# A change to a kernel

A Trainium2 kernel in raw Bass for eight cores. Each change is traced through the code before it is run; then its result is given, and at the end why.

## The inputs

From the reference program:

~~~python
kernel_name = 'mk_xattn_ffn_d2_seqx_r8_0dd54a'
~~~

The reference program's inputs, by name, type and shape, before any split over the cores:

~~~text
x: float32 [8, 256, 256]
ctx_2048: float32 [8, 64, 256]
L0_xattn_ln_w: float32 [256]
L0_xattn_ln_b: float32 [256]
L0_xattn_wq: float32 [2048, 256]
L0_xattn_wq_scale: float32 []
L0_xattn_q_in_scale: float32 [256]
L0_xattn_wqx: float32 [2048, 256]
L0_xattn_wqx_scale: float32 []
L0_xattn_qx_in_scale: float32 [256]
L0_xattn_wk: float32 [1024, 256]
L0_xattn_wk_scale: float32 []
L0_xattn_k_in_scale: float32 [256]
L0_xattn_wv: float32 [1024, 256]
L0_xattn_wv_scale: float32 []
L0_xattn_v_in_scale: float32 [256]
L0_xattn_w_kv_x: float32 [2048, 256]
L0_xattn_qln_w: float32 [128]
L0_xattn_qln_b: float32 [128]
L0_xattn_kln_w: float32 [128]
L0_xattn_kln_b: float32 [128]
L0_xattn_qxln_w: float32 [128]
L0_xattn_qxln_b: float32 [128]
L0_xattn_kxln_w: float32 [128]
L0_xattn_kxln_b: float32 [128]
L0_xattn_wproj: float32 [256, 4096]
L0_xattn_proj_w_scale: float32 []
L0_xattn_proj_in_scale: float32 []
L0_xattn_proj_smooth: float32 [4096]
L0_ffn_expert_bias: float32 [8]
L0_ffn_gate_w: float32 [8, 256]
L0_ffn_w1: float32 [8, 128, 256]
L0_ffn_w2: float32 [8, 256, 128]
L0_ffn_w3: float32 [8, 128, 256]
L0_ffn_sw1: float32 [128, 256]
L0_ffn_sw2: float32 [256, 128]
L0_ffn_sw3: float32 [128, 256]
L1_xattn_wq: float32 [256, 256]
L1_xattn_bq: float32 [256]
L1_xattn_wkv: float32 [512, 256]
L1_xattn_bkv: float32 [512]
L1_xattn_wp: float32 [256, 256]
L1_xattn_bp: float32 [256]
L1_ffn_select_weight: float32 [8, 256, 8]
L1_ffn_select_mean_diff: float32 [8, 256]
L1_ffn_imp_center: float32 [8]
L1_ffn_imp_slope: float32 [8]
L1_ffn_lora_update: float32 [8, 256, 8]
L1_ffn_lora_degen: float32 [8, 256, 8]
L1_ffn_bias_w: float32 [8, 256]
L1_ffn_debias_w: float32 [8, 256]
~~~

## The kernel

This version passes the check below. Parts that the changes do not touch are left out, as marked.

~~~python
import concourse.bass as bass
from concourse import mybir
from contextlib import ExitStack
import numpy as np
F32 = mybir.dt.float32
F32R = mybir.dt.float32r
BF16 = mybir.dt.bfloat16
F16 = mybir.dt.float16
U16 = mybir.dt.uint16
U32 = mybir.dt.uint32
ALU = mybir.AluOpType
ACT = mybir.ActivationFunctionType
AX = mybir.AxisListType
CORES = 8
B, S, SC, D, HD = 1, 256, 64, 256, 128
G, NH = 8, 16
KT = D // 128
TT = S // 128
# ... lines 19 to 21 left out
HEAD_SCALE = 1.0 / float(np.sqrt(HD))
Q_IN, QX_IN, K_IN, V_IN = range(4)
PARAMS = KT * 6 + 6 + 8 + 2 * NH
FP8_SHIFT = 2.0 ** 8
FP8_TOP = FP8_MAX / FP8_SHIFT
# ... lines 27 to 30 left out
    def tick(self, instruction):
        self.count += 1
        return instruction.then_inc(self.semaphore, 1)
    def settle(self):
        self.engine.wait_ge(self.semaphore, self.count)
# ... lines 36 to 46 left out
def attention_layer0(nc, sem, sb, early_sb, ps, P, work, w_q, xs_parts, x, ctxT, x1, x1_ready, ident, minus_half,
# ... lines 48 to 51 left out
    KINDS = (K_IN, Q_IN, QX_IN, V_IN)
    K_BANKS, CK_BANK, V_BANK, CV_BANKS = ((2, 3), (6, 7)), 4, 5, (5, 4)
    CHUNK = 512
# ... lines 55 to 57 left out
    vin = params[:, 0:KT * 6].rearrange("p (t n) -> p t n", t=KT)
    sca, vec, smooth = (params[:, first:first + n] for first, n in ((KT * 6, 6), (KT * 6 + 6, 8), (KT * 6 + 14, 2 * NH)))
    inv_smooth = sb("inv_smooth", [128, 2 * NH])
    inv_in = sb("inv_in", [128, 4, KT])
    in_scale = sb("in_scale", [128, 4, KT])
    in_affine = sb("in_affine", [128, 4, KT, 2])
    out_scale = sb("out_scale", [128, 1])
    q_affine = sb("q_affine", [128, 2, 2])
# ... lines 66 to 69 left out
    xs_hi, xs_lo = xs_parts[:, 0], xs_parts[:, 1]
# ... lines 71 to 96 left out
    w_kv = early_sb("w_kv", [128, 2, 2, KT, CHUNK], F32R)
    w_kvx = early_sb("w_kvx", [128, 2, 2, KT, CHUNK])
    z = early_sb("z", [128, TT, D])
    y_in = early_sb("y_in", [128, 4, KT * S], BF16)
    clipped_in = early_sb("clipped_in", [128, 2, KT * S], F16)
    xq = early_sb("xq", [128, 2, KT, S], F16)
    k_stats = early_sb("k_stats", [128, 2, TT, HALF_G, 3])
    k_var = early_sb("k_var", [128, 2, TT, HALF_G])
    k_norm = early_sb("k_norm", [128, TT, NG])
    kx_stats = early_sb("kx_stats", [2 * SC, HALF_G, 3])
    kx_norm = early_sb("kx_norm", [2 * SC, CHUNK])
    ps_q, ps_s = ps[:, 0:2], ps[:, 2:4]
    ps_pxT = ps[:, 4, 0:128]
    ps_pT = ps[:, 5].rearrange("p (k s) -> p k s", k=TT)
    ps_o = [(ps[:, own, 0:S], ps[:, cross, at:at + S]) for own, cross, at in (*[(6, 6, S)] * PAIR, (0, 1, 0), (6, 1, 0))]
    ps_out = ps[:, 7].rearrange("p (t d) -> p t d", t=TT)
    ps_zT = [ps[:, b, 0:S] for b in (5, 4)]
    ps_kx = ps[0:2 * SC, CK_BANK]
    def semaphores(names):
        return [sem("a0_" + name) for name in names.split()]
    (params_in, ctx_in, w_kx_in, w_vx_in, w_k0_in, w_k1_in, w_v0_in, w_v1_in, w_out_in, x_in, consts_ready,
     scales_ready, exp_warmed, blocks_zeroed) = semaphores(
# ... lines 119 to 126 stand in the diff
                                      "kT0_ready kT1_ready v_done v0_ready v1_ready")
    (kx_done, kx_var_ready, kx_rstd_ready, kx_shift_ready, kx_norm_ready, kxT_done, kxT_ready,
     vx_ready) = semaphores("kx_done kx_var_ready kx_rstd_ready kx_shift_ready kx_norm_ready kxT_done kxT_ready "
                            "vx_ready")
    (q_raw_ready, q_var_ready, q_rstd_ready, q_shift_ready, q_norm0_ready, q_norm1_ready, qT_done) = semaphores(
        "q_raw_ready q_var_ready q_rstd_ready q_shift_ready q_norm0_ready q_norm1_ready qT_done")
    (scores_done, top_ready, exp_ready, p_ready, pT_done, pT_ready, pv_done, y_ready, cat_ready,
     out_done, pxT_ready, y_cross_ready) = semaphores(
         "scores_done top_ready exp_ready p_ready pT_done pT_ready pv_done y_ready cat_ready out_done pxT_ready "
         "y_cross_ready")
    dve_order, pool_order = semaphores("dve_order pool_order")
    def head(i):
        return 0 <= i < NH
    def scored(step):
        return {-2: 0, -1: -1}.get(step, step + 1)
    def group_at(step, ahead):
        g, odd = divmod(step + ahead, 2)
        return g if not odd and 0 <= g < G else None
    def raws_done(g):
        return TT * g
    def context_in(which, loaded):
        for half in range(2):
            nc.sync.dma_start(w_kvx[:, which, half].rearrange("p t n -> p (t n)"), P["w_kvx"][which, half]
                              ).then_inc(loaded, 16)
# ... lines 151 to 156 stand in the diff
        context_in(1, w_vx_in)
    def gpsimd(pool, beside):
        pool_ticks = Ticks(pool, pool_order)
        tick, settle = pool_ticks.tick, pool_ticks.settle
        def keys_or_values_in(which, half, loaded):
            nc.gpsimd.dma_start(w_kv[:, which, half].rearrange("p t n -> p (t n)"), P["w_kv"][which, half]
                                ).then_inc(loaded, 16)
        def queries_in(g):
            nc.gpsimd.dma_start(w_q[:, g].rearrange("p t n -> p (t n)"), P["w_q"][g]).then_inc(w_q_in[g], 16)
        def output_in():
            nc.gpsimd.dma_start(w_out[:].rearrange("p c n -> p (c n)"), P["w_out"]).then_inc(w_out_in, 16)
        def power(var, out, var_ready, value, ready):
            pool.wait_ge(var_ready, value)
            rows, columns = out.shape
            nc.gpsimd.tensor_tensor(out, var, minus_half[0:rows, 0:columns], ALU.pow).then_inc(ready, 1)
        def keys_power(half):
            power(k_var[:, half].rearrange("p t g -> p (t g)"), k_rstd[:, half].rearrange("p t g -> p (t g)"),
                  k_var_ready, half + 1, k_rstd_ready)
        def queries_power(g):
            wait(pool, q_norm0_ready, g)
            power(q_var[:].rearrange("p t j -> p (t j)"), q_rstd[:].rearrange("p t j -> p (t j)"),
                  q_var_ready, g + 1, q_rstd_ready)
        def queries_normalised(g):
            pool.wait_ge(q_shift_ready, g + 1)
            wait(pool, qT_done, 2 * g)
            for j in range(4):
                cols = slice(j * HD, (j + 1) * HD)
                last = nc.gpsimd.tensor_scalar(q_norm[:, 0, cols], q_raw[:, g % 2, 0, cols], q_rstd[:, 0, j:j + 1],
                                               q_shift[:, j:j + 1], ALU.mult, ALU.add)
# ... lines 186 to 188 left out
        keys_or_values_in(0, 0, w_k0_in)
# ... lines 190 to 193 left out
        keys_or_values_in(0, 1, w_k1_in)
        nc.gpsimd.memset(vx[:], 0.0).then_inc(blocks_zeroed, 1)
        pool.wait_ge(consts_ready, 2)
        power(mv[:, :, 1], rstd[:], x_var_ready, 1, x_rstd_ready)
        keys_or_values_in(1, 0, w_v0_in)
        keys_or_values_in(1, 1, w_v1_in)
        for g in range(1, 4):
            queries_in(g)
        keys_power(0)
        queries_power(0)
        power(kx_var[:], kx_rstd[:], kx_var_ready, 1, kx_rstd_ready)
        queries_in(4)
        output_in()
        keys_power(1)
        for g in range(5, G):
            queries_in(g)
        for n in STEPS:
            if (g := group_at(n, 4)) is not None:
                queries_power(g)
            if (g := group_at(n, 4)) is not None:
                queries_normalised(g)
            beside(n)
    def scalar(act):
# ... lines 217 to 223 stand in the diff
        def input_high(i):
            act.wait_ge(xq_ready, i + 1)
            for kt in range(KT if i else 1):
                last = nc.scalar.activation(xs_hi[:, KINDS[i], kt, :], xq[:, i % 2, kt, :], ACT.Copy,
                                            scale=in_scale[:, KINDS[i], kt:kt + 1])
            last.then_inc(xs_hi_ready, 1)
        def context_normalised():
            act.wait_ge(kx_shift_ready, 1)
            act.wait_ge(kx_rstd_ready, 1)
            for j in range(HALF_G):
                cols = slice(j * HD, (j + 1) * HD)
                last = nc.scalar.activation(kx_norm[:, cols], ps_kx[:, cols], ACT.Identity, scale=kx_rstd[:, j:j + 1],
                                            bias=kx_shift[:, j:j + 1])
            last.then_inc(kx_norm_ready, 1)
        def context_values_out(c):
            act.wait_ge(vx_done, c + 1)
            act.wait_ge(blocks_zeroed, 1)
            for t in range(TT):
                keys = slice(t * SC, (t + 1) * SC)
                last = nc.scalar.activation(vx[keys, t, c * CHUNK:(c + 1) * CHUNK], ps[keys, CV_BANKS[c]], ACT.Copy)
            last.then_inc(vx_ready, 1)
        def keys_normalised(half):
            act.wait_ge(k_shift_ready, half + 1)
            for j in range(HALF_G):
                at = half * CHUNK + j * HD
                last = nc.scalar.activation(k_norm[:, 0, at:at + HD], ps[:, K_BANKS[half][0], j * HD:(j + 1) * HD],
                                            ACT.Identity, scale=k_rstd[:, half, 0, j:j + 1],
                                            bias=k_shift[:, half, j:j + 1])
            last.then_inc(k_norm0_ready, 1)
        def keys_out(half):
            act.wait_ge(kT_done, 2 * half + 1)
            first = half * HALF_G
            nc.scalar.activation(kT[:, first:first + 2].rearrange("p g s -> p (g s)"), ps[:, K_BANKS[half][0]],
                                 ACT.Identity, scale=vec[:, 2:3], bias=vec[:, 3:4]).then_inc(kT0_ready, 1)
        def values_out(half):
            act.wait_ge(v_done, 2 * half + 1)
            nc.scalar.activation(v[:, 0, half * CHUNK:(half + 1) * CHUNK], ps[:, V_BANK], ACT.Copy
                                 ).then_inc(v0_ready, 1)
        def first_queries_normalised():
            act.wait_ge(q_shift_ready, 1)
            for j in range(4):
                cols = slice(j * HD, (j + 1) * HD)
# ... lines 266 to 271 stand in the diff
                                 bias=q_affine[:, 0, 1:2]).then_inc(qT_ready, 1)
        def queries_raw(g):
            for t in range(TT):
                act.wait_ge(q_done, TT * g + t + 1)
                wait(act, (q_norm0_ready, q_norm1_ready)[t], g - 1)
                nc.scalar.activation(q_raw[:, g % 2, t, :], ps_q[:, t, :], ACT.Copy).then_inc(q_raw_ready, 1)
        def queries_out(g):
            for kind in range(2):
                act.wait_ge(qT_done, 2 * g + kind + 1)
                wait(act, scores_done, TT * (2 * g - 2))
                nc.scalar.activation(qT[:, g % 2, kind, :], ps_q[:, kind, :], ACT.Identity,
                                     scale=q_affine[:, kind, 0:1], bias=q_affine[:, kind, 1:2]).then_inc(qT_ready, 1)
        def exponential(i, t):
            s = i % 2
            act.wait_ge(top_ready, TT * i + t + 1)
            nc.scalar.activation(p[:, s, t], ps_s[:, t, 0:S], ACT.Exp, bias=top[:, s, t, 0:1],
                                 accum_out=total[:, s, t, 0:1])
            nc.scalar.activation(px[:, s, t], ps_s[:, t, S:S + SC], ACT.Exp, bias=top[:, s, t, 1:2],
                                 accum_out=total[:, s, t, 1:2]).then_inc(exp_ready, 1)
        def exponentials(i):
            wait(act, pT_done, i - 1)
# ... lines 293 to 297 left out
            nc.scalar.activation(pT[:, i % 2], ps_pT, ACT.Copy)
            nc.scalar.activation(pxT[:, i % 2], ps_pxT, ACT.Copy).then_inc(pT_ready, 1)
        def pair_probabilities_out(i):
            act.wait_ge(pT_done, i + 1)
            wait(act, pv_done, i - 1)
            nc.scalar.activation(pT[:, i % 2], ps_pT, ACT.Copy).then_inc(pT_ready, 1)
        def over_smooth(i):
            act.wait_ge(pv_done, i + 1)
            wait(act, cat_ready, i - 1)
            for part in range(2):
                c = part * NH + i
                last = nc.scalar.activation(y[:, i % 2, part * S:(part + 1) * S], ps_o[i][part], ACT.Copy,
                                            scale=inv_smooth[:, c:c + 1])
            last.then_inc(y_ready, 1)
        def pair_over_smooth(i):
            act.wait_ge(pv_done, i + 1)
            wait(act, cat_ready, i - 1)
            for j in range(TT):
                rows = slice(j * 128, (j + 1) * 128)
                last = nc.scalar.activation(y[:, i % 2, rows], ps_o[i][0][:, rows], ACT.Copy,
                                            scale=inv_smooth[:, PAIR + j:PAIR + j + 1])
# ... lines 319 to 329 stand in the diff
        input_high(2)
        input_scaled(3)
        input_high(3)
        keys_normalised(0)
        first_queries_normalised()
        values_out(0)
        context_normalised()
        keys_out(0)
        first_queries_out()
        for n in STEPS:
            if n == -2:
                exponentials(0)
                values_out(1)
                keys_normalised(1)
                queries_raw(1)
                keys_out(1)
                context_values_out(0)
            if n == -1:
                queries_raw(2)
                context_values_out(1)
            if (g := group_at(n, 5)) is not None and n >= 0:
# ... lines 351 to 355 left out
            if head(n - 1):
                over_smooth(n - 1)
            if head(n):
                probabilities_out(n)
        exponential(PAIR + 1, 0)
        pair_probabilities_out(PAIR)
        exponential(PAIR + 1, 1)
        over_smooth(PAIR - 1)
        pair_over_smooth(PAIR)
        pair_probabilities_out(PAIR + 1)
        pair_over_smooth(PAIR + 1)
    def vector(dve, beside):
        ticks = Ticks(dve, dve_order)
        tick, settle = ticks.tick, ticks.settle
        def input_parameters():
            for kind in range(4):
                tick(nc.vector.tensor_scalar(inv_in[:, kind, :], vin[:, :, 2 + kind], FP8_SHIFT, None, ALU.mult))
            settle()
            tick(nc.vector.reciprocal(inv_in[:], inv_in[:]))
            settle()
# ... lines 376 to 395 stand in the diff
            settle()
            for t in range(TT):
                tick(nc.vector.bn_aggr(mv[:, t, :], stats[:, t, :]))
            settle()
            nc.vector.tensor_scalar(mv[:, :, 1], mv[:, :, 1], 1.0 + EPS, EPS * EPS, ALU.mult, ALU.add
                                    ).then_inc(x_var_ready, 1)
        def normalised():
            dve.wait_ge(x_rstd_ready, 1)
            for t in range(TT):
                last = nc.vector.tensor_scalar(z[:, t, :], x[:, t, :], mv[:, t, 0:1], rstd[:, t:t + 1],
                                               ALU.subtract, ALU.mult)
            last.then_inc(z_ready, 1)
        def fp8_rounded(values, clipped, out):
            tick(nc.vector.tensor_scalar(clipped, values, FP8_TOP, -FP8_TOP, ALU.min, ALU.max))
            settle()
# ... lines 411 to 427 stand in the diff
            fp8_rounded(y_in[:, i], clipped_in[:, i % 2], xq[:, i % 2].rearrange("p k s -> p (k s)")
                        ).then_inc(xq_ready, 1)
# ... lines 430 to 436 stand in the diff
                    in1=xs_hi[:, KINDS[i], kt, :].bitcast(F32), op0=ALU.mult, op1=ALU.subtract)
            last.then_inc(xs_ready, 1)
        def pair_statistics(stats, src):
            tick(nc.vector.bn_stats(stats.rearrange("p a n -> p (a n)"), src.rearrange("p (a f) -> p f a", a=2)))
        def variances(var, stats, ready):
            settle()
            nc.vector.tensor_scalar(var, stats, 1.0 / HD, EPS, ALU.mult, ALU.add).then_inc(ready, 1)
        def key_statistics(half, t):
            dve.wait_ge(k_done, 2 * half + t + 1)
            for j in range(0, HALF_G, 2):
                pair_statistics(k_stats[:, half, t, j:j + 2], ps[:, K_BANKS[half][t], j * HD:(j + 2) * HD])
        def key_variances(half):
            variances(k_var[:, half].rearrange("p t g -> p (t g)"),
                      k_stats[:, half].rearrange("p t g n -> p (t g) n")[:, :, 2], k_var_ready)
        def key_shifts(half):
            dve.wait_ge(k_rstd_ready, half + 1)
            nc.vector.scalar_tensor_tensor(out=k_shift[:, half], in0=k_stats[:, half, 0, :, 1], scalar=-1.0,
                                           in1=k_rstd[:, half, 0], op0=ALU.mult, op1=ALU.mult
                                           ).then_inc(k_shift_ready, 1)
        def keys_normalised(half):
            for j in range(HALF_G):
                at = half * CHUNK + j * HD
                last = nc.vector.tensor_scalar(k_norm[:, 1, at:at + HD], ps[:, K_BANKS[half][1], j * HD:(j + 1) * HD],
# ... lines 460 to 462 left out
        def keys_out(half):
            dve.wait_ge(kT_done, 2 * half + 2)
            first = half * HALF_G + 2
            nc.vector.tensor_scalar(kT[:, first:first + 2].rearrange("p g s -> p (g s)"), ps[:, K_BANKS[half][1]],
                                    vec[:, 2:3], vec[:, 3:4], ALU.mult, ALU.add).then_inc(kT1_ready, 1)
# ... lines 468 to 471 left out
            dve.wait_ge(kx_done, 1)
            for j in range(0, HALF_G, 2):
                pair_statistics(kx_stats[:, j:j + 2], ps_kx[:, j * HD:(j + 2) * HD])
            variances(kx_var[:], kx_stats[:, :, 2], kx_var_ready)
        def context_shifts():
            dve.wait_ge(kx_rstd_ready, 1)
            nc.vector.scalar_tensor_tensor(out=kx_shift[:], in0=kx_stats[:, :, 1], scalar=-1.0, in1=kx_rstd[:],
                                           op0=ALU.mult, op1=ALU.mult).then_inc(kx_shift_ready, 1)
        def context_keys_out():
            dve.wait_ge(kxT_done, 1)
            nc.vector.tensor_scalar(kxT[:].rearrange("p g a s -> p (g a s)"), ps[:, CK_BANK], vec[:, 6:7], vec[:, 7:8],
                                    ALU.mult, ALU.add).then_inc(kxT_ready, 1)
        def first_query_statistics(t):
            dve.wait_ge(q_done, t + 1)
            for j in range(0, 4, 2):
                pair_statistics(q_stats[:, t, j:j + 2], ps_q[:, t, j * HD:(j + 2) * HD])
        def first_queries_normalised():
            for j in range(4):
                cols = slice(j * HD, (j + 1) * HD)
                last = nc.vector.tensor_scalar(q_norm[:, 1, cols], ps_q[:, 1, cols], q_stats[:, 1, j, 1:2],
# ... lines 492 to 497 stand in the diff
        def query_statistics(g):
            for t in range(TT):
                dve.wait_ge(q_raw_ready, raws_done(g - 1) + t + 1)
                wait(dve, q_norm1_ready, g)
                for j in range(0, 4, 2):
                    pair_statistics(q_stats[:, t, j:j + 2], q_raw[:, g % 2, t, j * HD:(j + 2) * HD])
        def query_variances():
            variances(q_var[:], q_stats[:, :, :, 2], q_var_ready)
        def query_shifts(g):
            dve.wait_ge(q_rstd_ready, g + 1)
            wait(dve, q_norm0_ready, g)
            nc.vector.scalar_tensor_tensor(out=q_shift[:], in0=q_stats[:, 0, :, 1], scalar=-1.0, in1=q_rstd[:, 0, :],
                                           op0=ALU.mult, op1=ALU.mult).then_inc(q_shift_ready, 1)
        def queries_normalised(g):
            wait(dve, qT_done, 2 * g)
            for j in range(4):
                cols = slice(j * HD, (j + 1) * HD)
                last = nc.vector.tensor_scalar(q_norm[:, 1, cols], q_raw[:, g % 2, 1, cols], q_stats[:, 1, j, 1:2],
                                               q_rstd[:, 1, j:j + 1], ALU.subtract, ALU.mult)
            last.then_inc(q_norm1_ready, 1)
# ... lines 518 to 538 left out
        def pair_cross_over_smooth(i):
            dve.wait_ge(pv_done, i + 1)
            dve.wait_ge(cat_ready, i - 1)
            for j in range(TT):
                rows, c = slice(j * 128, (j + 1) * 128), NH + PAIR + j
                last = nc.vector.tensor_scalar(y[:, i % 2, S + j * 128:S + (j + 1) * 128], ps_o[i][1][:, rows],
                                               inv_smooth[:, c:c + 1], None, ALU.mult)
            last.then_inc(y_cross_ready, 1)
        def output_rounded(i):
            s = i % 2
            dve.wait_ge(y_ready, i + 1)
            wait(dve, y_cross_ready, i - PAIR + 1)
            wait(dve, out_done, i - CAT_SLOTS + 1)
            fp8_rounded(y[:, s], clipped[:, s], cat[:, i % CAT_SLOTS].rearrange("p i s -> p (i s)")
                        ).then_inc(cat_ready, 1)
        def result(t):
            dve.wait_ge(out_done, PAIR + t + 1)
            nc.vector.scalar_tensor_tensor(out=x1[:, t], in0=ps_out[:, t], scalar=out_scale[:, 0:1], in1=x[:, t],
                                           op0=ALU.mult, op1=ALU.add).then_inc(x1_ready, 1)
        dve.wait_ge(x_in, 16)
        statistics(x)
# ... lines 560 to 566 stand in the diff
        input_rounded(1)
        input_low(0)
        input_rounded(2)
        input_low(1)
        key_statistics(0, 0)
        input_low(2)
# ... lines 573 to 578 stand in the diff
        first_query_statistics(1)
        query_variances()
        keys_normalised(0)
        context_statistics()
        query_shifts(0)
        first_queries_normalised()
        context_shifts()
        keys_out(0)
        first_queries_out()
        values_out(0)
        context_keys_out()
        for t in range(TT):
            key_statistics(1, t)
        key_variances(1)
        for n in STEPS:
            if head(scored(n)):
                tops(scored(n))
            if (g := group_at(n, 4)) is not None and g != 1:
                query_variances()
            if n == -2:
# ... lines 599 to 614 left out
            if (g := group_at(n, 4)) is not None and g != 1:
                query_shifts(g)
                queries_normalised(g)
            beside(n)
        tops(PAIR + 1)
        pair_cross_out(PAIR)
        output_rounded(PAIR - 2)
        probability(PAIR + 1, 0)
        beside(PAIR)
        probability(PAIR + 1, 1)
        pair_cross_over_smooth(PAIR)
        output_rounded(PAIR - 1)
        output_rounded(PAIR)
        pair_cross_out(PAIR + 1)
        def second_pair_scaled():
            pair_cross_over_smooth(PAIR + 1)
        def second_pair_rounded():
            output_rounded(PAIR + 1)
        return result, second_pair_scaled, second_pair_rounded
    def tensor(pe, beside):
        def rows_transposed():
            pe.wait_ge(consts_ready, 2)
            keep_busy(nc, ps[:, 0], ident, 11)
            pe.wait_ge(z_ready, 1)
            for t in range(TT):
                for kt in range(KT):
                    last = nc.tensor.transpose(ps_zT[kt][:, t * 128:(t + 1) * 128], z[:, t, kt * 128:(kt + 1) * 128],
                                               ident[:])
            last.then_inc(zT_done, 1)
        def linear(out, kind, t, w, done):
            rows = slice(t * 128, (t + 1) * 128)
            for kt in range(KT):
                for n, part in enumerate((xs_hi, xs_lo)):
                    last = nc.tensor.matmul(out, part[:, kind, kt, rows], w[:, kt], start=kt + n == 0,
# ... lines 649 to 654 stand in the diff
            pe.wait_ge(y_in_ready, len(KINDS))
            for kt in range(KT):
                for c in range(2):
                    last = nc.tensor.matmul(ps[c * SC:(c + 1) * SC, CK_BANK], ctxT[:, kt, 0],
                                            w_kvx[:, 0, c, kt], start=kt == 0, stop=kt == KT - 1,
                                            skip_group_check=True)
            last.then_inc(kx_done, 1)
        def context_keys_transposed():
            pe.wait_ge(kx_norm_ready, 1)
            for j in range(HALF_G):
                last = nc.tensor.transpose(ps[:, CK_BANK, j * 2 * SC:(j + 1) * 2 * SC],
                                           kx_norm[:, j * HD:(j + 1) * HD], ident[:])
            last.then_inc(kxT_done, 1)
        def context_values(c):
            pe.wait_ge((v1_ready, kxT_ready)[c], (2, 1)[c])
            pe.wait_ge(w_vx_in, 32)
            for kt in range(KT):
# ... lines 672 to 682 stand in the diff
            for i in range(2):
                for gg in range(2):
                    for t in range(TT):
                        g = half * HALF_G + 2 * i + gg
                        last = nc.tensor.transpose(ps[:, K_BANKS[half][i], gg * S + t * 128:gg * S + (t + 1) * 128],
                                                   k_norm[:, t, g * HD:(g + 1) * HD], ident[:])
                last.then_inc(kT_done, 1)
        def values(t, half):
            pe.wait_ge((w_v0_in, w_v1_in)[half], 16)
            pe.wait_ge(xs_ready, KINDS.index(V_IN) + 1)
            if t:
                pe.wait_ge(v0_ready, half + 1)
            elif half:
                pe.wait_ge(v1_ready, half)
            linear(ps[:, V_BANK], V_IN, t, w_kv[:, 1, half], v_done)
        def queries(g):
            pe.wait_ge(w_q_in[g], 16)
            wait(pe, q_raw_ready, raws_done(g - 1))
            wait(pe, qT_ready, 2 if g == 1 else 2 * g - 2)
            places = [(n, t) for t in range(TT) for n in range(2)]
            for n, t in places if g else sorted(places):
                kind, cols = (Q_IN, QX_IN)[n], slice(n * 2 * HD, (n + 1) * 2 * HD)
                pe.wait_ge(xs_ready, KINDS.index(kind) + 1)
                linear(ps_q[:, t, cols], kind, t, w_q[:, g, :, cols], q_done if n else None)
        def queries_transposed(g):
# ... lines 708 to 711 left out
            for kind in range(2):
                for h in range(2):
                    for t in range(TT):
                        col = (2 * kind + h) * HD
                        last = nc.tensor.transpose(ps_q[:, kind, h * S + t * 128:h * S + (t + 1) * 128],
# ... lines 717 to 759 left out
                                        stop=True)
            last.then_inc(pv_done, 1)
        def projected(i):
            pe.wait_ge(cat_ready, i + 1)
            if i == 0:
                pe.wait_ge(w_out_in, 16)
            for part in range(2):
                for t in range(TT):
                    last = nc.tensor.matmul(ps_out[:, t, :], cat[:, i % CAT_SLOTS, part, t * 128:(t + 1) * 128],
                                            w_out[:, part * NH + i, :], start=i + part + t == 0, stop=False,
                                            skip_group_check=True)
            last.then_inc(out_done, 1)
        def pair_projected(i):
            t = i - PAIR
            pe.wait_ge(cat_ready, i + 1)
            wait(pe, x1_ready, t)
            for part in range(2):
                for j in range(TT):
                    last = nc.tensor.matmul(ps_out[:, t, :], cat[:, i % CAT_SLOTS, part, j * 128:(j + 1) * 128],
                                            w_out[:, part * NH + PAIR + j, :], start=False,
                                            stop=part + j == TT, skip_group_check=True)
# ... lines 781 to 789 stand in the diff
        queries_transposed(0)
        values(1, 0)
        context_keys_transposed()
        for n in STEPS:
            if n == -2:
                scores(0)
                values(0, 1)
                queries(1)
                values(1, 1)
                keys_transposed(1)
                context_values(0)
                queries(2)
                context_values(1)
            if n >= 0 and head(scored(n)):
                scores(scored(n))
            if head(n - 1):
                values_weighted(n - 1)
            if head(n):
                probabilities_transposed(n)
            if head(n - PROJECTED_LATER):
                projected(n - PROJECTED_LATER)
# ... lines 811 to 830 left out
def row_tile_layers(nc, sem, sb, ps, P, work, w_q, xs_parts, ctx2T, x1, x1_ready, ident, minus_half, freed, freed_at,
# ... lines 832 to 841 left out
    HALF = D // OT * SC // DH
# ... lines 843 to 885 left out
    half = sb("half", [128, TT, NE])
# ... lines 887 to 896 left out
    w_kv = sb("w_kv", [128, KT, 2 * D])
# ... lines 898 to 945 left out
    def semaphores(prefix, names):
        return [sem(prefix + name) for name in names.split()]
    (moe_in, a1_in, f1_in, consts_ready, padding_made, masks_made, w_whole_ready, diag_ready, own_ready, kk_done, kk_ready, vv_done,
     wT_done, wT_ready, scales_done, wp_scale_ready, bq_over_ready, k_blocks_ready, v_blocks_ready,
     late_order) = semaphores(
        "late_", "moe_in a1_in f1_in consts_ready padding_made masks_made w_whole_ready diag_ready own_ready kk_done kk_ready vv_done "
        "wT_done wT_ready scales_done wp_scale_ready bq_over_ready k_blocks_ready v_blocks_ready order")
    (m_var_ready, m_rstd_ready, z_ready, zT_done, zT_ready, logits_done, m_exp_ready, chosen_ready, up_high_in,
     up_low_ready, zT_high_ready, zT_low_ready, up_done, th_ready,
     h_ready, hT_done, hT_ready, down_done, x2_ready) = semaphores(
        "m_", "var_ready rstd_ready z_ready zT_done zT_ready logits_done exp_ready chosen_ready up_high_in "
        "up_low_ready zT_high_ready zT_low_ready up_done th_ready "
        "h_ready hT_done hT_ready down_done x2_ready")
    (a_var_ready, a_rstd_ready, inv_ready, inv_diag_ready, whole_ready, wholeT_done, xT_ready, q_done, qT_ready, scores_done, shifted_ready,
     a_exp_ready, pT_done, pT_ready, pT_beside_ready, o_done, o_whole_ready, oT_done, oqT_ready, out_done, biased_ready,
     x3_ready) = semaphores(
        "a1_", "var_ready rstd_ready inv_ready inv_diag_ready whole_ready wholeT_done xT_ready q_done qT_ready scores_done shifted_ready "
        "exp_ready pT_done pT_ready pT_beside_ready o_done o_whole_ready oT_done oqT_ready out_done biased_ready x3_ready")
    (f_var_ready, f_rstd_ready, rows_ready, rowsT_done, rowsT_ready, zz_ready, dots_done, norm_ready, sq_ready,
     arg_ready, f_exp_ready, f_chosen_ready, cT_done, cT_ready, back_done, twice_ready, result_ready) = semaphores(
# ... lines 966 to 981 left out
    def sync(sp):
        def by_rows(name):
            return P[name].rearrange("(t p) n -> p t n", p=128)
        sp.wait_ge(freed, freed_at)
        for dst, src in ((gate_w[:], by_rows("gate_w")), (gate_b[:], P["gate_b"].partition_broadcast(128))):
            sp.dma_start(dst, src).then_inc(moe_in, 16)
        for dst, src in ((w_raw[:, 0], by_rows("a1_wq")), (w_raw[:, 1], by_rows("a1_wp")), (w_kv[:], by_rows("a1_wkv")),
# ... lines 989 to 991 left out
            sp.dma_start(dst, src).then_inc(a1_in, 16)
        for dst, src in ((w_f[:], by_rows("f1_w")), (debias[:], by_rows("f1_debias")),
                         (center[:], P["f1_center"].partition_broadcast(128)),
                         (slope[:], P["f1_slope"].partition_broadcast(128))):
            sp.dma_start(dst, src).then_inc(f1_in, 16)
        for dst, src in ((up[:].rearrange("p e t n -> p (e t n)"), P["up"]),
                         (down[:].rearrange("p e n -> p (e n)"), P["down"])):
            sp.dma_start(dst, src).then_inc(moe_in, 16)
        sp.wait_ge(padding_made, 1)
        sp.dma_start(back[0:BACK], P["f1_back"]).then_inc(f1_in, 16)
        for t in range(TT):
            sp.wait_ge(result_ready, t + 1)
            sp.dma_start(out.rearrange("(p t) d -> p t d", p=128)[:, t], scaled[:, t]).then_inc(out_stored, 16)
        sp.wait_ge(out_stored, 16 * TT)
    def gpsimd(pool):
# ... lines 1007 to 1041 left out
        def biased(t):
            pool.wait_ge(x2_ready, t + 1)
            pool.wait_ge(a1_in, A1_IN)
            nc.gpsimd.tensor_tensor(x2_biased[:, t], x2[:, t], bp_rows[:], ALU.add).then_inc(biased_ready, 1)
        def twice_kept(t):
            pool.wait_ge(rows_ready, TT)
            nc.gpsimd.tensor_tensor(twice[:, t], x3[:, t], rows[:, t], ALU.add).then_inc(twice_ready, 1)
# ... lines 1049 to 1071 left out
    def scalar(act):
# ... lines 1073 to 1086 left out
        def rows_out(t):
            act.wait_ge(zT_done, t + 1)
# ... lines 1089 to 1119 left out
        def exponentials(t, ot):
            act.wait_ge(shifted_ready, OT * t + ot + 1)
            part = p[:, t, ot * HALF:(ot + 1) * HALF]
            nc.scalar.activation(part, part, ACT.Exp, scale=x_soft[:, t:t + 1]).then_inc(a_exp_ready, 1)
# ... lines 1124 to 1188 left out
    def vector(dve):
        ticks = Ticks(dve, late_order)
        tick, settle = ticks.tick, ticks.settle
        def weights_whole(w):
# ... lines 1193 to 1200 left out
            for i in range(OT):
                last = nc.vector.tensor_scalar(w_raw[:, w, i], w_raw[:, w, i], w_inv[:, w, i:i + 1], NEAREST, ALU.mult,
                                               ALU.add)
# ... lines 1204 to 1224 left out
        def value_blocks():
            dve.wait_ge(vv_done, 1)
            tick(nc.vector.tensor_tensor(values[:], ps[:, VV_BANK, 0:D], bv_rows[:], ALU.add))
# ... lines 1228 to 1244 left out
        def variance_ready(layer, t, ready):
            settle()
            nc.vector.tensor_scalar(mv[:, layer, t, 1:2], mv[:, layer, t, 1:2], EPS, None, ALU.add).then_inc(ready, 1)
# ... lines 1248 to 1262 left out
        def router_scores(t):
            dve.wait_ge(m_exp_ready, t + 1)
            tick(nc.vector.tensor_scalar(score[:, t], score[:, t], 1.0, None, ALU.add))
# ... lines 1266 to 1268 left out
            tick(nc.vector.tensor_tensor(choice[:, t], score[:, t], gate_b[:], ALU.add))
# ... lines 1270 to 1276 left out
        def expert_weights(t):
# ... lines 1278 to 1280 left out
            tick(nc.vector.scalar_tensor_tensor(out=chosen[:, t], in0=number[:], scalar=best_no[:, t, 1:2],
                                                in1=chosen[:, t], op0=ALU.is_equal, op1=ALU.add))
# ... lines 1283 to 1288 left out
        def hidden(u):
            t, e, s = unit(u)
            dve.wait_ge(th_ready, u + 1)
            tick(nc.vector.scalar_tensor_tensor(out=gated[:, s], in0=th[:, s], scalar=1.0, in1=ps[:, up_bank(u), 0:HID],
                                                op0=ALU.add, op1=ALU.mult))
# ... lines 1294 to 1298 left out
        def experts_added(t):
            dve.wait_ge(down_done, NE * (t + 1))
            nc.vector.tensor_tensor(x2[:, t], ps[:, SUM_BANKS[t], 0:D], x1[:, t], ALU.add).then_inc(x2_ready, 1)
# ... lines 1302 to 1307 left out
        def rows_whole(t):
# ... lines 1309 to 1318 left out
            nc.vector.tensor_scalar(centered[:, t], centered[:, t], x_step[:, t:t + 1], NEAREST, ALU.mult, ALU.add
# ... lines 1320 to 1334 left out
        def output_whole(t):
# ... lines 1336 to 1349 left out
            nc.vector.tensor_scalar(o[:, t], o[:, t], o_inv[:, t:t + 1], NEAREST, ALU.mult, ALU.add
# ... lines 1351 to 1356 left out
        def attention_added(t):
            dve.wait_ge(biased_ready, t + 1)
            settle()
            nc.vector.tensor_tensor(x3[:, t], scaled[:, t], x2_biased[:, t], ALU.add).then_inc(x3_ready, 1)
# ... lines 1361 to 1374 left out
        def gate_arguments():
            dve.wait_ge(zz_ready, TT)
            dve.wait_ge(dots_done, TT)
            nc.vector.scalar_tensor_tensor(out=norm[:], in0=products[:, :, NS:NS + N], scalar=-2.0,
                                           in1=spread(zz[:], [128, TT, N]), op0=ALU.mult, op1=ALU.add
# ... lines 1380 to 1386 left out
            tick(nc.vector.tensor_reduce(f_score[:], sq[:].rearrange("p t (n s) -> p t n s", s=SEL), AX.X, ALU.add))
# ... lines 1388 to 1391 left out
        def adapter_chosen():
            dve.wait_ge(f_exp_ready, 1)
            tick(nc.vector.tensor_scalar(f_score[:], f_score[:], 1.0, None, ALU.add))
# ... lines 1395 to 1431 left out
        def beside(step):
            if step in UP_LOW_STEPS:
                i = UP_LOW_STEPS.index(step)
                up_lows(i, i + 1)
            if step in WHOLE_STEPS:
                weights_whole(WHOLE_STEPS.index(step))
# ... lines 1438 to 1441 left out
        def layers(first_layers_result, second_pair_scaled, second_pair_rounded):
# ... lines 1443 to 1445 left out
            normalised(0, 0, x1, z, m_rstd_ready, z_ready)
# ... lines 1447 to 1453 left out
            for u in range(UNITS):
# ... lines 1455 to 1457 left out
                if u == 1:
                    normalised(0, 1, x1, z, m_rstd_ready, z_ready)
# ... lines 1460 to 1496 left out
    def tensor(pe):
# ... lines 1498 to 1503 left out
        def context_keys():
            pe.wait_ge(a1_in, A1_IN)
            for ot in range(OT):
                for kt in range(KT):
                    last = nc.tensor.matmul(ps[:, KK_BANK, ot * SC:(ot + 1) * SC],
                                            w_kv[:, kt, ot * 128:(ot + 1) * 128], ctx2T[:, kt, 0], start=kt == 0,
                                            stop=kt == KT - 1)
            last.then_inc(kk_done, 1)
        def context_values():
            for kt in range(KT):
                last = nc.tensor.matmul(ps[:, VV_BANK, 0:D], ctx2T[:, kt].rearrange("p a s -> p (a s)"),
                                        w_kv[:, kt, D:2 * D], start=kt == 0, stop=kt == KT - 1)
# ... lines 1516 to 1534 left out
        def rows_transposed(t):
            pe.wait_ge(z_ready, t + 1)
            wait(pe, m_exp_ready, t)
            tile_transposed(bank(0), z[:, t], zT_done)
# ... lines 1539 to 1543 left out
        def expert_up(u):
# ... lines 1545 to 1553 left out
            for kt in range(KT):
                for n, (rows_part, up_part) in enumerate(parts):
# ... lines 1556 to 1719 left out
def megakernel(nc, P, out):
    sem = nc.alloc_semaphore
    out_stored = sem("out_stored")
    with nc.cleanup_on_exit(), ExitStack() as kept:
# ... lines 1724 to 1730 left out
        ps = kept.enter_context(nc.psum_tensor("ps", [128, 8, 512], F32))
# ... lines 1732 to 1748 left out
        def _(sp):
            attention0.sync(sp)
            late.sync(sp)
# ... lines 1752 to 1771 left out
def kernel(**inputs):
# ... lines 1773 to 1787 left out
    laid = {
        "w_q": by_partitions(np.concatenate([a0(n).T.reshape(D, G, 2 * HD) for n in ("wq", "wqx")], axis=2)
                             ).transpose(2, 0, 1, 3).reshape(G, 128, -1),
        "w_kv": np.stack([by_chunks(a0(n).T) for n in ("wk", "wv")]),
# ... lines 1792 to 1824 left out
    P = {name[3:]: nc.dram_tensor(name, a.shape, F32, kind="ExternalInput").ap() for name, a in cores[0].items()}
    out = nc.dram_tensor("out", (B, S, D), F32, kind="ExternalOutput").ap()
# ... lines 1827 to 1829 left out
~~~

## The check

Each version is built for the chip and then run in the instruction-level simulator with its race detector on. The run must end, and the outputs must be finite and agree with the reference within bounds. A version can fail by a data race, a semaphore race, a deadlock, NaN or inf, wrong values, a read of memory that it has not written, or a refusal by the build. The simulator fills memory that was never written with NaN and refuses most reads of bytes that still belong to an earlier tile.

## Change 1, to the kernel above

~~~diff
--- before.py
+++ after.py
@@ -119,8 +119,8 @@
         "params_in ctx_in w_kx_in w_vx_in w_k0_in w_k1_in w_v0_in w_v1_in w_out_in x_in consts_ready scales_ready "
         "exp_warmed blocks_zeroed")
     w_q_in = [sem(f"a0_w_q{g}_in") for g in range(G)]
-    (x_var_ready, x_rstd_ready, z_ready, zT_done, affine_ready, y_in_ready, y_half_ready, xq_ready, xs_hi_ready,
-     xs_ready) = semaphores("x_var_ready x_rstd_ready z_ready zT_done affine_ready y_in_ready y_half_ready xq_ready xs_hi_ready "
+    (x_var_ready, x_rstd_ready, z_ready, zT_done, in_params_ready, y_in_ready, first_half_ready, xq_ready, xs_hi_ready,
+     xs_ready) = semaphores("x_var_ready x_rstd_ready z_ready zT_done in_params_ready y_in_ready first_half_ready xq_ready xs_hi_ready "
                             "xs_ready")
     (k_done, k_var_ready, k_rstd_ready, k_shift_ready, k_norm0_ready, k_norm1_ready, kT_done, kT0_ready, kT1_ready, v_done,
      v0_ready, v1_ready) = semaphores("k_done k_var_ready k_rstd_ready k_shift_ready k_norm0_ready k_norm1_ready kT_done "
@@ -151,6 +151,7 @@
     def sync(sp):
         sp.dma_start(x[:], P["x"][0].rearrange("(p t) d -> p t d", p=128)).then_inc(x_in, 16)
         sp.dma_start(params[:], P["params"]).then_inc(params_in, 16)
+        sp.wait_ge(x_in, 16)
         sp.dma_start(ctxT[:].rearrange("p t a s -> p (t a s)"), P["ctxT"]).then_inc(ctx_in, 16)
         context_in(0, w_kx_in)
         sp.wait_ge(w_v0_in, 16)
@@ -217,7 +218,7 @@
         def input_scaled(i):
             for kt in range(KT if i else 1):
                 if kt:
-                    act.wait_ge(y_half_ready, 1)
+                    act.wait_ge(first_half_ready, 1)
                 last = nc.scalar.activation(y_in[:, i, kt * S:(kt + 1) * S], ps_zT[kt], ACT.Identity,
                                             scale=in_affine[:, KINDS[i], kt, 0:1], bias=in_affine[:, KINDS[i], kt, 1:2])
             last.then_inc(y_in_ready, 1)
@@ -266,6 +267,7 @@
                 last = nc.scalar.activation(q_norm[:, 0, cols], ps_q[:, 0, cols], ACT.Identity,
                                             scale=q_rstd[:, 0, j:j + 1], bias=q_shift[:, j:j + 1])
             last.then_inc(q_norm0_ready, 1)
+            act.wait_ge(scales_ready, 1)
         def first_queries_out():
             act.wait_ge(qT_done, 1)
             nc.scalar.activation(qT[:, 0, 0, :], ps_q[:, 0, :], ACT.Identity, scale=q_affine[:, 0, 0:1],
@@ -319,11 +321,11 @@
             last.then_inc(y_ready, 1)
         act.wait_ge(consts_ready, 1)
         nc.scalar.activation(exp_warm[:], minus_half[:, 0:1], ACT.Exp).then_inc(exp_warmed, 1)
-        act.wait_ge(affine_ready, 1)
+        act.wait_ge(in_params_ready, 1)
         act.wait_ge(zT_done, 1)
         input_scaled(0)
         input_scaled(1)
-        act.wait_ge(scales_ready, 1)
+        act.wait_ge(in_params_ready, 2)
         input_high(0)
         input_scaled(2)
         input_high(1)
@@ -376,20 +378,21 @@
             for i, kind in enumerate(KINDS):
                 last = nc.vector.tensor_tensor(in_affine[:, kind], vin[:, :, 0:2],
                                                spread(inv_in[:, kind], [128, KT, 2]), ALU.mult)
-            last.then_inc(affine_ready, 1)
+            last.then_inc(in_params_ready, 1)
+        def input_scales():
+            for kind in range(4):
+                last = nc.vector.tensor_scalar(in_scale[:, kind, :], vin[:, :, 2 + kind], sca[:, kind:kind + 1],
+                                               FP8_SHIFT, ALU.mult, ALU.mult)
+            last.then_inc(in_params_ready, 1)
         def parameters():
-            for kind in range(4):
-                tick(nc.vector.tensor_scalar(in_scale[:, kind, :], vin[:, :, 2 + kind], sca[:, kind:kind + 1], FP8_SHIFT,
-                                             ALU.mult, ALU.mult))
             tick(nc.vector.tensor_scalar(inv_smooth[:], smooth, FP8_SHIFT, None, ALU.mult))
             tick(nc.vector.tensor_scalar(out_scale[:], sca[:, 4:5], sca[:, 5:6], FP8_SHIFT, ALU.mult, ALU.mult))
             settle()
             tick(nc.vector.reciprocal(inv_smooth[:], inv_smooth[:]))
-            for kind in range(2):
-                tick(nc.vector.tensor_scalar(q_affine[:, kind, :], vec[:, 4 * kind:4 * kind + 2], HEAD_SCALE, None,
-                                             ALU.mult))
-            settle()
-            nc.vector.tensor_copy(in_scale[:, 0, 0:1], in_scale[:, 0, 0:1]).then_inc(scales_ready, 1)
+            tick(nc.vector.tensor_scalar(q_affine[:, 0, :], vec[:, 0:2], HEAD_SCALE, None, ALU.mult))
+            settle()
+            nc.vector.tensor_scalar(q_affine[:, 1, :], vec[:, 4:6], HEAD_SCALE, None, ALU.mult
+                                    ).then_inc(scales_ready, 1)
         def statistics(src):
             for t in range(TT):
                 tick(nc.vector.bn_stats(stats[:, t, :], src[:, t, :]))
@@ -411,17 +414,18 @@
             return nc.vector.tensor_scalar(out.bitcast(U16), clipped.bitcast(U16), FP8_TIES, FP8_TIES, ALU.add,
                                            ALU.subtract)
         def first_input_scaled():
-            dve.wait_ge(affine_ready, 1)
+            dve.wait_ge(in_params_ready, 1)
             dve.wait_ge(zT_done, 1)
             kind, kt = KINDS[0], 1
             nc.vector.tensor_scalar(y_in[:, 0, kt * S:(kt + 1) * S], ps_zT[kt], in_affine[:, kind, kt, 0:1],
-                                    in_affine[:, kind, kt, 1:2], ALU.mult, ALU.add).then_inc(y_half_ready, 1)
-            dve.wait_ge(y_half_ready, 1)
+                                    in_affine[:, kind, kt, 1:2], ALU.mult, ALU.add).then_inc(first_half_ready, 1)
+            dve.wait_ge(first_half_ready, 1)
         def first_input_high():
             dve.wait_ge(xq_ready, 1)
+            dve.wait_ge(in_params_ready, 2)
             kind, kt = KINDS[0], 1
-            tick(nc.vector.tensor_scalar(xs_hi[:, kind, kt, :], xq[:, 0, kt, :], in_scale[:, kind, kt:kt + 1], None,
-                                         ALU.mult))
+            nc.vector.tensor_scalar(xs_hi[:, kind, kt, :], xq[:, 0, kt, :], in_scale[:, kind, kt:kt + 1], None,
+                                    ALU.mult).then_inc(first_half_ready, 1)
         def input_rounded(i):
             dve.wait_ge(y_in_ready, i + 1)
             wait(dve, xs_ready, i - 1)
@@ -430,7 +434,7 @@
         def input_low(i):
             dve.wait_ge(xs_hi_ready, i + 1)
             if i == 0:
-                settle()
+                dve.wait_ge(first_half_ready, 2)
             for kt in range(KT):
                 last = nc.vector.scalar_tensor_tensor(
                     out=xs_lo[:, KINDS[i], kt, :], in0=xq[:, i % 2, kt, :], scalar=in_scale[:, KINDS[i], kt:kt + 1],
@@ -492,6 +496,7 @@
                                                q_rstd[:, 1, j:j + 1], ALU.subtract, ALU.mult)
             last.then_inc(q_norm1_ready, 1)
         def first_queries_out():
+            dve.wait_ge(scales_ready, 1)
             dve.wait_ge(qT_done, 2)
             nc.vector.tensor_scalar(qT[:, 0, 1, :], ps_q[:, 1, :], q_affine[:, 1, 0:1], q_affine[:, 1, 1:2], ALU.mult,
                                     ALU.add).then_inc(qT_ready, 1)
@@ -560,7 +565,7 @@
         dve.wait_ge(params_in, 16)
         input_parameters()
         normalised()
-        parameters()
+        input_scales()
         first_input_scaled()
         input_rounded(0)
         first_input_high()
@@ -573,6 +578,7 @@
         input_rounded(3)
         key_statistics(0, 1)
         key_variances(0)
+        parameters()
         first_query_statistics(0)
         input_low(3)
         key_shifts(0)
@@ -649,6 +655,18 @@
                                             stop=kt + n == KT)
             if done:
                 last.then_inc(done, 1)
+        def first_keys():
+            pe.wait_ge(w_k0_in, 16)
+            pe.wait_ge(xs_hi_ready, 1)
+            pe.wait_ge(first_half_ready, 2)
+            for t in range(TT):
+                for n, part in enumerate((xs_hi, xs_lo)):
+                    if n:
+                        pe.wait_ge(xs_ready, 1)
+                    for kt in range(KT):
+                        last = nc.tensor.matmul(ps[:, K_BANKS[0][t]], part[:, K_IN, kt, t * 128:(t + 1) * 128],
+                                                w_kv[:, 0, 0, kt], start=kt + n == 0, stop=kt + n == KT)
+                last.then_inc(k_done, 1)
         def context_keys():
             pe.wait_ge(ctx_in, 16)
             pe.wait_ge(w_kx_in, 32)
@@ -672,11 +690,10 @@
                 last = nc.tensor.matmul(ps[:, CV_BANKS[c]], ctxT[:, kt].rearrange("p a s -> p (a s)"),
                                         w_kvx[:, 1, c, kt], start=kt == 0, stop=kt == KT - 1)
             last.then_inc(vx_done, 1)
-        def keys(half):
-            pe.wait_ge((w_k0_in, w_k1_in)[half], 16)
-            pe.wait_ge(xs_ready, KINDS.index(K_IN) + 1)
-            for t in range(TT):
-                linear(ps[:, K_BANKS[half][t]], K_IN, t, w_kv[:, 0, half], k_done)
+        def second_keys():
+            pe.wait_ge(w_k1_in, 16)
+            for t in range(TT):
+                linear(ps[:, K_BANKS[1][t]], K_IN, t, w_kv[:, 0, 1], k_done)
         def keys_transposed(half):
             pe.wait_ge(k_norm0_ready, half + 1)
             pe.wait_ge(k_norm1_ready, half + 1)
@@ -781,9 +798,9 @@
             last.then_inc(out_done, 1)
         rows_transposed()
         keep_busy(nc, ps[:, 0], ident, 13)
-        keys(0)
+        first_keys()
         queries(0)
-        keys(1)
+        second_keys()
         context_keys()
         values(0, 0)
         keys_transposed(0)
~~~

### Trace

1. The hunks in order.
   - Semaphore names: `affine_ready` becomes `in_params_ready`, and `y_half_ready` becomes `first_half_ready`.
   - `sync`: adds `sp.wait_ge(x_in, 16)` before the `ctxT` load.
   - ACT `input_scaled`: takes the new name for its half wait.
   - ACT `first_queries_normalised`: ends with `act.wait_ge(scales_ready, 1)`.
   - ACT main line: waits `in_params_ready` at 1 and then 2; its `scales_ready` wait before `input_high(0)` goes.
   - DVE: new `input_scales` writes `in_scale`; `parameters` keeps `inv_smooth`, `out_scale`, `q_affine`.
   - DVE `first_input_scaled`, `first_input_high`, `input_low(0)`: `first_half_ready` counts 1 and 2; a tick and a settle go.
   - DVE `first_queries_out`: waits `scales_ready`.
   - DVE main line: `input_scales()` takes the old place and `parameters()` moves after `key_variances(0)`.
   - PE: `first_keys` and `second_keys` replace `keys`; banks 2, 3 and 6, 7.

2. Names. The left-hand tuple and the string both hold ten names in the same order: x_var, x_rstd, z, zT, in_params, y_in, first_half, xq, xs_hi, xs. The printed uses of the old names are all replaced, and both calls of `keys` are replaced. This closes.

3. `sync`. The load of `x`, issued two lines earlier by the same queue, increments `x_in` by 16. The wait needs nothing else, and no other DMA shown increments `x_in`. It only delays `ctxT` and the `w_kvx` load. `context_keys` still waits `ctx_in` 16 and `w_kx_in` 32. No cycle.

4. `in_params_ready`: can a wait be met by the wrong increment? Increment 1 sits on the last `in_affine` `tensor_tensor`; increment 2 on the last of four `in_scale` `tensor_scalar`s. Both come from VectorE, which the Trainium skill (PSUM page) calls a strict FIFO queue, with engine-attached updates firing on completion. Value 1 therefore means `in_affine`, and value 2 adds `in_scale`. ACT waits 1 before `input_scaled(0)` and 2 before `input_high(0)`; nothing clears the semaphore. DVE waits 1 in `first_input_scaled` and 2 in `first_input_high`. Distinct values come from one ordered source, so this closes.

5. `in_scale` readers. The VectorE page warns that the pipeline DRAIN does not make a same-engine read of a fresh scalar safe, so each DVE read needs a wait. `first_input_high` uses `in_scale[:, kind, kt:kt + 1]` as a pointer scalar, directly after `dve.wait_ge(in_params_ready, 2)`. `input_low(0..3)` read it later on the same queue, so that wait covers them. ACT's `input_high(0..3)` stand after its own wait for 2. The input `sca`/`vin` comes from `params`, ordered by `dve.wait_ge(params_in, 16)` before `input_parameters`. All readers are covered.

6. `first_half_ready`. The first increment is on the DVE write of `y_in[:, 0, 256:512]`, and DVE itself waits for 1. The second is on `xs_hi[:, 2, 1, :]`. ACT's wait in `input_scaled(1)` at kt 1 is for 1; it keeps ACT off bank 4 while DVE reads it. A count already at 2 also satisfies it truthfully, because DVE waited for 1 before going on. `input_low(0)` waits 2 and then reads both halves of `xs_hi`: kt 0 through `xs_hi_ready` 1 from ACT, kt 1 through this count. The removed tick and settle are replaced.

7. Did the removed settle cover anything else? In `input_rounded(0)`, `fp8_rounded` settles its clip before rounding, and the rounding's `xq_ready` is waited by `first_input_high`. `Ticks.count` moves only with ticks, so dropping both the call to `tick` and its increment keeps the count equal to the increments. A settle later cannot wait for a missing tick.

8. `parameters`, moved. Ticks: `inv_smooth` scaled, `out_scale`; settle; reciprocal, `q_affine[:, 0]`; settle; then `q_affine[:, 1]` with `scales_ready` +1. The reciprocal reads settled data, and the final increment follows completion of all earlier writes. `vec[:, 0:2]` and `vec[:, 4:6]` equal the old `4 * kind` slices for kind 0 and 1. The operands are fp32 columns with an immediate, legal on VectorE in SBUF.

9. Readers after the move. ACT `first_queries_out` uses `q_affine[:, 0]`; the new wait precedes it, with `values_out(0)`, `context_normalised` and `keys_out(0)` between. Later `queries_out` and `over_smooth` are behind the same wait. DVE's `first_queries_out` waits `scales_ready` itself and precedes `pair_cross_over_smooth` and `result`, which read `inv_smooth` and `out_scale`. Do ACT's earlier readers lose a wait? `keys_normalised(0)` uses `k_rstd` and `k_shift`; `input_scaled` uses `in_affine`; `keys_out(0)` reads `vec`, loaded before `in_params_ready` could rise. None needs the late scales.

10. Deadlock through `scales_ready`. DVE reaches `parameters` after `key_variances(0)`, which needs `k_done` up to 2 from `first_keys`. ACT waits for `scales_ready` only after `q_shift_ready` 1, which DVE gives in `query_shifts(0)`, itself later than `parameters`. The wait is already met there. No cycle.

11. `first_keys`. Waits: `w_k0_in` 16, `xs_hi_ready` 1, `first_half_ready` 2. For t = 0, n = 0, it reads kt 0 (ACT's half) and kt 1 (DVE's half). Then `xs_ready` 1 admits `xs_lo`. Start at (n, kt) = (0, 0) only; stop at kt + n = 2, which is (1, 1) only. `k_done` goes to 1, then 2 for t = 1. The groups are in banks 2 and 3, one each, so neither clears the other's written bits. The four products are the old ones, only reordered.

12. Can PE pausing inside bank 2 stall DVE? `xs_ready` 1 comes from `input_low(0)`, preceded by `input_rounded(1)`, which needs `y_in_ready` 2 from ACT. ACT needs `zT_done`, already given by `rows_transposed`. DVE reads bank 2 only after `k_done` 1. Progress is assured.

13. `second_keys` drops the `xs_ready` wait. PE has already passed `xs_ready` 1 in `first_keys`, and `K_IN` is `KINDS[0]`, so `xs_hi` and `xs_lo` for it are complete. It waits `w_k1_in` 16 and writes banks 6 and 7, giving `k_done` 3 and 4, which `key_statistics(1, t)` expects.

14. Weighing. No fault was found. The riskiest new access is PE's early read of `xs_hi[:, K_IN, 1]` before any `xs_ready`; `pe.wait_ge(first_half_ready, 2)` closes it. The next is the late `q_affine`, closed by the added waits on ACT and DVE. Remaining doubt lies in readers within the left-out lines. The forecast is a pass.

Verdict before the run: it passes the check (chance of passing: 91 in 100).

### Result

The version passed the check.

## Why change 1 passed

A near version deadlocked:

~~~text
DeadlockException: Deadlock detected!
simulate(): machine quiescent with 12 timeline(s) still parked — deadlock:
  Core 0: PE waits for ACT, ACT waits for PE.
  Core 0: PE is stuck at I-1780 (EventSemaphore, just before kernel.py:653): a0_xs_hi_ready (Sem135) is 0 and must be >= 1. ACT I-237 (Activation, kernel.py:228) would add 1, but comes 4 instructions after I-231, where ACT is stuck; 3 more instructions would add to it.
  Core 0: ACT is stuck at I-231 (Activation, kernel.py:222): a0_zT_done (Sem130) is 0 and must be >= 1. PE I-1795 (Matmult, kernel.py:659) would add 1, but comes 12 instructions after I-1780, where PE is stuck.
[cut]
~~~

From that version to this one:

~~~diff
--- before.py
+++ after.py
@@ -642,16 +642,4 @@
             pe.wait_ge(consts_ready, 2)
             keep_busy(nc, ps[:, 0], ident, 11)
-        def first_keys():
-            pe.wait_ge(w_k0_in, 16)
-            pe.wait_ge(xs_hi_ready, 1)
-            pe.wait_ge(first_half_ready, 2)
-            for t in range(TT):
-                for n, part in enumerate((xs_hi, xs_lo)):
-                    if n:
-                        pe.wait_ge(xs_ready, 1)
-                    for kt in range(KT):
-                        last = nc.tensor.matmul(ps[:, K_BANKS[0][t]], part[:, K_IN, kt, t * 128:(t + 1) * 128],
-                                                w_kv[:, 0, 0, kt], start=kt + n == 0, stop=kt + n == KT)
-                last.then_inc(k_done, 1)
             pe.wait_ge(z_ready, 1)
             for t in range(TT):
@@ -668,4 +656,16 @@
             if done:
                 last.then_inc(done, 1)
+        def first_keys():
+            pe.wait_ge(w_k0_in, 16)
+            pe.wait_ge(xs_hi_ready, 1)
+            pe.wait_ge(first_half_ready, 2)
+            for t in range(TT):
+                for n, part in enumerate((xs_hi, xs_lo)):
+                    if n:
+                        pe.wait_ge(xs_ready, 1)
+                    for kt in range(KT):
+                        last = nc.tensor.matmul(ps[:, K_BANKS[0][t]], part[:, K_IN, kt, t * 128:(t + 1) * 128],
+                                                w_kv[:, 0, 0, kt], start=kt + n == 0, stop=kt + n == KT)
+                last.then_inc(k_done, 1)
         def context_keys():
             pe.wait_ge(ctx_in, 16)
~~~

The riskiest point is the start of PE's work. PE runs `rows_transposed()`, then `first_keys()`, whose second wait is `pe.wait_ge(xs_hi_ready, 1)`. That count comes from ACT's `input_high(0)`, which stands behind `act.wait_ge(zT_done, 1)`. PE alone raises `zT_done`, so the transposes must be issued before `first_keys` waits. Here `rows_transposed` still ends in `pe.wait_ge(z_ready, 1)`, the transposes and `last.then_inc(zT_done, 1)`, and `first_keys` is a separate function after `linear`.

In the near version, `def first_keys():` stood inside that function's text, after `keep_busy(nc, ps[:, 0], ident, 11)`. The z wait and transposes thereby became the tail of `first_keys`, behind its waits. The message shows this: PE is stuck on `a0_xs_hi_ready` at 0, ACT I-231 waits for `a0_zT_done`, and PE I-1795, which would raise it, comes 12 instructions after the stuck I-1780.

The rule, from the code and the message: an engine issues in order, so an increment written after a wait cannot help to satisfy that wait. The other new reads are closed by `in_params_ready` 2, `first_half_ready` 2 and `scales_ready`.

The trace in hindsight. The forecast was right. Step 12 decided it: "ACT needs `zT_done`, already given by `rows_transposed`" is the order that the near version broke, though it was raised only for the pause at `xs_ready`. The same line also clears the entry wait on `xs_hi_ready`, which step 11 lists without a cycle check. Step 14's doubt about readers in left-out lines is settled by the pass, as far as the simulator goes; chip behaviour is not run.

To carry over. When a new function with waits is added to one engine's program, check that the increments its producers depend on are still issued by that engine before those waits, and that the insertion has not split a neighbouring function's body.
